# A change to a kernel

A Trainium2 kernel in raw Bass. Each change is traced through the code before it is run; then its result is given, and at the end why.

## The inputs

From the reference program:

~~~python
kernel_name = 'mk_gnn_preln_d4_gnn_r8_78c9fd'
~~~

The reference program's inputs, by name, type and shape:

~~~text
x: float32 [6250, 64]
src: int32 [206250]
dst: int32 [206250]
edge_type_16: int32 [206250]
edge_type_32: int32 [206250]
edge_weight: float32 [206250]
L1_gnn_beta: float32 [2]
L2_gnn_weight: float32 [16, 64, 64]
L3_gnn_basis: float32 [30, 64, 64]
L3_gnn_coeff: float32 [32, 30]
L3_gnn_self_weight: float32 [64, 64]
L3_gnn_bias: float32 [64]
~~~

## The kernel

This version passes the check below. Parts that the changes do not touch are left out, as marked.

~~~python
import concourse.bass as bass
from concourse import mybir
from contextlib import ExitStack
F32 = mybir.dt.float32
BF16 = mybir.dt.bfloat16
I32 = mybir.dt.int32
ALU = mybir.AluOpType
ACT = mybir.ActivationFunctionType
AX = mybir.AxisListType.X
P = 128
ITEMS = 6
RING = 6
LONG = 12
THREE = 3
CREDIT = 16
D = 64
ROW = D + 1
# ... lines 18 to 29 left out
        self.last = nodes - (self.blocks - 1) * P
# ... lines 31 to 50 left out
        self.rest, at = {}, 0
# ... lines 52 to 61 left out
    def __init__(self, n, last, spare=0):
        self.n, self.last, self.spare = n, last, spare
# ... lines 64 to 67 left out
        self.rnd, self.slot = g // RING, g % RING
        self.two, self.three = g % 2, g % 3
class Piece:
    def __init__(self, rnd, slot):
        self.g, self.slot, self.two = rnd * TURNS + slot, slot, slot % 2
def gnn_program(nc, x, src, dst, type_a, type_b, weight, beta, w_a, basis, coeff, w_self, bias, out):
    pl = Plan(x.shape[0], src.shape[0], w_a.shape[0], coeff.shape[0], basis.shape[0])
    NB, LANES, COLS, NI, NG = pl.blocks, pl.lanes, pl.cols, pl.items, pl.groups
    CH = pl.stage
# ... lines 77 to 88 left out
    with ctx:
        def sb(name, shape, dt=F32):
            return ctx.enter_context(nc.sbuf_tensor(name, shape, dt))
        def sem(name):
            return ctx.enter_context(nc.semaphore(name))
# ... lines 94 to 106 left out
        wgt_c, pos_c, tmp_c, earlier = zcol(3), zcol(5), zcol(6), zcol(7)[0:NB, :]
# ... lines 108 to 174 left out
        before = sb("before", [P, P])
# ... lines 176 to 180 left out
        zeros = sb("zeros", [P, P])
# ... lines 182 to 209 left out
        rows_flat = Z[:, 2 * NB * D + NB * ROW:2 * NB * D + NB * ROW + RING * ITEMS * ROW]
# ... lines 211 to 221 left out
        hot_t = sb("hot_t", [P, RING, ITEMS, P], BF16)
# ... lines 223 to 225 left out
        hot_cols += [hot_t.rearrange("p s j e -> p (s j e)")[:, k * COLS:(k + 1) * COLS] for k in range(2)]
        local_t = hot_t.rearrange("p s j e -> p (s j e)")[:, 0:(FULL_TURNS + 1) * P].rearrange("p (c l) -> p c l", l=P)
        less_ident_b = sb("less_ident_b", [P, P], BF16)
        less_lane = sb("less_lane", [P, 1])
        score = sb("score", [P, 3, ITEMS])
        diagonal = sb("diagonal", [P, 2, ITEMS, P], BF16)
        prod = sb("prod", [P, 2, ITEMS, D])
        run = sb("run", [P, RING * ITEMS], BF16)
# ... lines 234 to 236 left out
        reached = hot_t[0:NB, :, :, :].rearrange("p s j n -> p (s j n)")
        shifted = sb("shifted", [P, 2, ITEMS])
# ... lines 239 to 244 left out
        ps = ctx.enter_context(nc.psum_tensor("ps", [P, 8, 512], F32))
        pbig, prow, p_max, p_sum = ps[:, 0:4, :], ps[:, 4:6, :], ps[:, 6, :], ps[:, 7, :]
        p_v = pbig[:, 0:2, :]
        numbers_2, numbers_7 = ps[:, 2, 0:P], ps[:, 7, 0:P]
        dot = ps[:, 2, P:P + 2 * ITEMS].rearrange("p (s j) -> p s j", s=2)
# ... lines 250 to 265 stand in the diff
        p_rank = pbig.rearrange("p (s a) c -> p s (a c)", s=2)
        loaded_dst, loaded_src, loaded_w, loaded_types = sem("loaded_dst"), sem("loaded_src"), sem("loaded_w"), sem("loaded_types")
        loaded_basis, loaded_small = sem("loaded_basis"), sem("loaded_small")
        iota_made, consts_made = sem("iota_made"), sem("consts_made")
        relw_made, relw_kept, relw_stored = sem("relw_made"), sem("relw_kept"), sem("relw_stored")
        pads_made, pads_stored = sem("pads_made"), sem("pads_stored")
# ... lines 272 to 298 left out
        blk_turned, ht_kept = sem("blk_turned"), sem("ht_kept")
        self_made, part_made, part_kept = sem("self_made"), sem("part_made"), sem("part_kept")
# ... lines 301 to 304 left out
        local_loaded = [sem("local_loaded0"), sem("local_loaded1")]
        hot_t_made, pen_made, fallen = sem("hot_t_made"), sem("pen_made"), sem("fallen")
        hot_f_made = sem("hot_f_made")
        factor_kept = sem("factor_kept")
        dst_rows, multiplied, dotted, scored, scored_b = sem("dst_rows"), sem("multiplied"), sem("dotted"), sem("scored"), sem("scored_b")
# ... lines 310 to 315 stand in the diff
        EDGE, AGNN, PLAIN = "edge", "agnn", "plain"
        class Pass:
            def __init__(self, kind, every, gather, column=0, table=None):
                self.p = every
                self.kind, self.column, self.table = kind, column, table
                self.every = every * NG
                self.gather = gather * NG
# ... lines 323 to 325 left out
            def gathers(self, at):
                return self.nth * -(-(NG - at.slot) // RING) + at.rnd
# ... lines 328 to 330 left out
        def packed(at, j):
            two = at.known[j // 2]
            return (two - (two >> 12) * 4096, two >> 12)[j % 2]
        def first_place(at):
            return packed(at, 0).with_bounds(min_val=0, max_val=(NB - 1) * ROW)
        def offset_of(at, j):
            return packed(at, j).with_bounds(min_val=0, max_val=j * ROW) if j else 0
# ... lines 338 to 341 left out
        def run_pass(eng, steps, count=NG, blocks=None):
            low, high = min(o for o, _ in steps), max(o for o, _ in steps)
            first = -low + RING
            assert first + RING * pl.loops + high <= count
            def turn(i):
                for off, step in steps:
                    if 0 <= i + off < count:
                        step(At(i + off))
            for i in range(-high, first):
                turn(i)
            for t in range(pl.loops):
                for k in range(RING):
                    turn(first + t * RING + k)
                    for step in blocks.get(k, ()):
                        step(Rank(t, t * RING + (RING - 1)))
            for j, i in enumerate(range(first + RING * pl.loops, count - low)):
                turn(i)
                for r, k in pl.rest.get(j, ()):
                    for step in blocks.get(k, ()):
                        step(Rank(r, pl.whole_by(r) - 1, r - pl.loops + 1))
            for r in pl.ends_last:
                for k in range(RING):
                    for step in blocks.get(k, ()):
                        step(Rank(r, NG - 1, r - pl.loops + 1))
# ... lines 366 to 372 left out
        WIDTH = {2: 256, 3: 512}
# ... lines 374 to 401 left out
        def _(sp):
# ... lines 403 to 406 left out
            for to, given, loaded in ((dst_c, dst, loaded_dst), (wgt_c, weight, loaded_w), (src_c, src, loaded_src),
                                      (typ_c, type_a, loaded_types), (typ_b, type_b, loaded_types)):
                laned = given[0:whole].rearrange("(p c) -> p c", c=COLS)
                for start, end in LANE_CUTS:
                    sp.dma_start(to[start:end, :], laned[start:end, :]).then_inc(loaded, 16)
                if pl.left:
                    sp.dma_start(to[pl.full:P, 0:pl.left], given[whole:].unsqueeze(0)).then_inc(loaded, 16)
                if pl.left and given is weight:
                    sp.dma_start(wgt_c[pl.full:P, pl.left:COLS], weight[0:COLS - pl.left].unsqueeze(0)).then_inc(loaded_w, 16)
            sp.wait_ge(pads_made, 1)
            sp.dma_start(bins_dst.rearrange("(p k n) f -> p k (n f)", p=P, n=PADS),
                         pads[:, :].unsqueeze(1).to_broadcast([P, NI // PADS, PADS * FIELDS])).then_inc(pads_stored, 16)
            sp.dma_start(basis_sb, basis.rearrange("b i o -> b (i o)")).then_inc(loaded_basis, 16)
            sp.dma_start(coeff_t[:, :], coeff.rearrange("r b -> b r"), allow_slow_non_contiguous=True).then_inc(loaded_basis, 16)
            sp.dma_start(bias_sb[:, :], bias.unsqueeze(0).to_broadcast([P, D])).then_inc(loaded_small, 16)
            sp.dma_start(beta_sb[:, :], beta.unsqueeze(0).to_broadcast([P, 2])).then_inc(loaded_small, 16)
# ... lines 423 to 456 left out
            def chunk(every, c, s, size):
                sp.wait_ge(pen_made, done(every + (c - 1) * RING - 1))
                sp.dma_start(local_row[:, s, 0:size], locals_[bass.ds(c * CHUNK, size)].unsqueeze(0).to_broadcast([P, size])).then_inc(local_loaded[s], 16)
            def first_chunks(every):
                sp.wait_ge(pen_made, done(every - 1))
                for s in range(2):
                    sp.dma_start(local_row[:, s, :], locals_[s * CHUNK:(s + 1) * CHUNK].unsqueeze(0).to_broadcast([P, CHUNK])).then_inc(local_loaded[s], 16)
# ... lines 464 to 505 left out
        def _(pool):
# ... lines 507 to 517 left out
            def scatter(n, s):
                pool.wait_ge(staged[s], (n + 1) * 16)
                for c in range(CH):
                    run, last = c // THREE, c % THREE == THREE - 1 or c == CH - 1
                    if last and run:
                        pool.wait_ge(scattered[s][(run - 1) % 2], (n * RUN_COLS[(run - 1) % 2] + sum(RUNS[(run - 1) % 2:run:2])) * 16)
                    elif last and n + s:
                        pool.wait_ge(scattered[1 - s][LAST_RUN], (n + s) * RUN_COLS[LAST_RUN] * 16)
                    nc.gpsimd.indirect_dma_start(
                        bins_dst, bass.IndirectOffsetOnAxis(ap=slot_d[0:LANES, s, c, FIELDS:FIELDS + 1], axis=0),
                        slot_d[0:LANES, s, c, 0:FIELDS], None).then_inc(scattered[s][run % 2], 16)
# ... lines 529 to 535 left out
            def gather(ps_):
                used = msg_made if ps_.scaled else summed
                width = ROW if ps_.softmax else D
                for g in range(NG):
                    at, ago = At(g), At(g - 1) if g else None
                    pool.wait_ge(used, done(g + (ps_.gather if ps_.scaled else ps_.every) - RING))
                    for j in range(ITEMS):
                        if j == THREE - 1 and ago:
                            pool.wait_ge(gathered[ago.slot], (ps_.gathers(ago) + 1) * (16 * THREE))
                        if j == ITEMS - 1:
                            pool.wait_ge(half_gathered[at.slot], (ps_.gathers(at) + 1) * (16 * THREE))
                        nc.gpsimd.indirect_dma_start(
                            rows[:, at.slot, j, 0:width], None, ps_.table,
                            bass.IndirectOffsetOnAxis(ap=pdi[:, g * ITEMS + j, ps_.column:ps_.column + 1], axis=0)).then_inc(
                                (half_gathered if j < THREE else gathered)[at.slot], 16)
# ... lines 551 to 559 left out
        def _(act):
            for s in (hot_t_made, pen_made, fallen, keep_made, exp_made):
                act.sem_inc(s, CREDIT + NG)
# ... lines 563 to 568 left out
            for k in range(8):
                act.wait_ge(relw_made, k + 1)
                nc.scalar.copy(relw_sb[:, k * 512:(k + 1) * 512], p_rel[k % 2]).then_inc(relw_kept, 1)
# ... lines 572 to 576 left out
            def work(ps_):
                e = ps_.every
                def penalty(at):
                    act.wait_ge(local_loaded[at.part], 16 * ((ps_.p - 1) * LOADS[at.part] + at.turn + 1))
                    nc.scalar.activation(pen_t[:, at.slot, :], local_row[:, at.part, at.slot * ITEMS * P:(at.slot + 1) * ITEMS * P],
                                         ACT.Abs, bias=less_lane[:, 0:1], scale=BIG).then_inc(pen_made, 1)
                def narrow_hots(at):
                    act.wait_ge(pen_made, done(e + at.g))
                    nc.scalar.activation(hot_t[:, at.slot, :, :].rearrange("p j e -> p (j e)"), pen_t[:, at.slot, :], ACT.Relu,
                                         bias=ones[:, 0:1], scale=-1.0 / BIG).then_inc(hot_t_made, 1)
                def exponentials(at):
                    act.wait_ge(shift_made, done(e + at.g))
                    nc.scalar.activation(msg[:, at.two, :, D], shifted[:, at.two, :], ACT.Exp)
                    nc.scalar.activation(p_exp[:, at.two, :], shifted[:, at.two, :], ACT.Exp).then_inc(exp_made, 1)
                def falls(at):
                    act.wait_ge(risen, done(e + at.g))
                    nc.scalar.activation(fall[:, at.two, :], rise[:, at.three, :], ACT.Relu, scale=-1.0).then_inc(fallen, 1)
# ... lines 594 to 599 stand in the diff
                    nc.scalar.activation(blk_sq, from_, ACT.Square, scale=scale, accum_out=to).then_inc(blk_root, 1)
                    act.wait_ge(blk_root, root_of(p, at, k + 1))
                def sums_root(at):
                    act.wait_ge(blk_step(1), step_of(p, at, 1))
                    nc.scalar.activation(blk_c[:, 0:1], blk_c[:, 0:1], ACT.Sqrt).then_inc(blk_root, 1)
# ... lines 605 to 616 left out
                def turned_kept(at):
                    act.wait_ge(blk_turned, block_of(p, at) + 1)
                    act.wait_ge(part_made, part_of(p, at, 0))
                    nc.scalar.copy(ht[:, :], p_turn[p]).then_inc(ht_kept, 1)
                def part_copied(c):
                    def one(at):
# ... lines 623 to 626 left out
                        to = stg[p - 2][spare_of(at)][:, c * WIDTH[p]:(c + 1) * WIDTH[p]]
                        nc.scalar.copy(to, p_part[p][c % len(p_part[p])]).then_inc(part_kept, 1)
                    return one
                def idle(at):
                    pass
                steps, blocks = [], {}
                if ps_.softmax:
# ... lines 634 to 640 stand in the diff
                elif p == 1:
                    blocks = {0: [length(3, 0)]}
                elif p == 2:
                    blocks = {0: [deviation(7, 0)], 1: [turned_kept]}
                    for c in range(PARTS[p]):
# ... lines 646 to 650 left out
                run_pass(act, steps, blocks=blocks)
# ... lines 652 to 657 left out
            for given, rels in ((w_a, pl.rel_a), (rel_w, pl.rel_b), (w_self.unsqueeze(0), 1)):
# ... lines 659 to 671 left out
        def _(dve):
            for s in (factor_kept, hot_f_made, msg_made, added):
                dve.sem_inc(s, CREDIT)
            for s in (multiplied, dotted, scored, group_max, max_made, top_made, risen, shift_made, scored_b):
                dve.sem_inc(s, CREDIT + NG)
# ... lines 677 to 702 left out
            v.tensor_scalar(lane_64[:, :], lane[:, 0:1], -64.0, None, ALU.add)
# ... lines 704 to 708 left out
            v.memset(zeros[:, :], 0.0)
# ... lines 710 to 713 left out
            link(v.tensor_tensor(last_key[:, :], last_key[:, :], lane[:, 0:1], ALU.add))
# ... lines 715 to 751 left out
            with dve.If(is_wide == 1):
                dve.wait_ge(hot_col_used, WIDE_AT + CREDIT)
                dve.wait_ge(loaded_src, EACH)
                for k, (keys, less) in enumerate(((src_c, out_w), (dst_c, in_w))):
# ... lines 756 to 759 left out
                    with dve.Fori(0, NB) as b:
                        turn = k * NB + b
                        with dve.Fori(0, P) as n:
# ... lines 763 to 765 left out
                            v.tensor_tensor(tmp_c, tmp_c, wgt_c, ALU.add).then_inc(joined, 1)
                            v.tensor_scalar(node_no[:, 0:1], node_no[:, 0:1], 1.0, None, ALU.add).then_inc(numbered, 1)
# ... lines 768 to 773 left out
                        v.reduce_max(block_max[:, :], p_max[:, 0:P], AX).then_inc(block_max_made, 1)
                        dve.wait_ge(block_max_made, turn + 1)
                        dve.wait_ge(node_max_spread, turn + 1)
                        v.tensor_copy(node_max[:, :], p_max[:, 0:P]).then_inc(node_max_kept, 1)
                        dve.wait_ge(node_max_kept, turn + 1)
                        v.tensor_scalar(run_max[:, bass.ds(b, 1)], block_max[:, :], 1.0, None, ALU.mult)
                        with dve.Fori(0, P) as n:
# ... lines 781 to 784 left out
                            v.tensor_scalar(node_no[:, 1:2], node_no[:, 1:2], 1.0, None, ALU.add).then_inc(numbered_2, 1)
                            v.tensor_tensor(less, less, tmp_c, ALU.subtract).then_inc(lessened, 1)
# ... lines 787 to 800 left out
            v.tensor_scalar(bin_half[:, :], bin_key[:, :], 0.5, None, ALU.add).then_inc(keys_made, 1)
# ... lines 802 to 804 left out
            v.tensor_scalar(precedes[:, :], p_col[0:NB, P:P + NB], bin_half[:, 0:1], None, ALU.is_gt).then_inc(items_made, 1)
# ... lines 806 to 809 left out
            for part, (start, end) in enumerate(zip([0] + pl.ends, pl.ends)):
# ... lines 811 to 820 left out
                v.tensor_tensor(from_low[:, 0:n], earlier[:, cut], from_low[:, 0:n], ALU.subtract).then_inc(from_made, 1)
# ... lines 822 to 880 left out
            def piece(at):
                cols = bass.ds(at.g * PC, PC)
                dve.wait_ge(piece_used, at.g + 1)
                v.tensor_tensor(high_hot[:, at.two, :, :], iota_ps[:, 0:NB].unsqueeze(1).to_broadcast([P, PC, NB]),
                                high_c[:, cols].unsqueeze(2).to_broadcast([P, PC, NB]), ALU.is_equal).then_inc(high_made, 1)
# ... lines 886 to 888 left out
                v.tensor_tensor(parted[:, at.slot, 0:PC * 3 * NB].rearrange("p (c k b) -> p c k b", c=PC, k=3),
                                high_hot[:, at.two, :, :].unsqueeze(2).to_broadcast([P, PC, 3, NB]),
                                exp_3[:, :, cols].rearrange("p k c -> p c k").unsqueeze(3).to_broadcast([P, PC, 3, NB]),
# ... lines 892 to 895 left out
            for k in range(1, 3):
                link(v.tensor_tensor(out_sum[:, :], p_sum[:, k * NB:(k + 1) * NB], out_sum[:, :], ALU.add))
            v.memset(x_sb[:, :, :], 0.0).then_inc(x_cleared, 1)
            def bc(col, n=D):
                return col.unsqueeze(2).to_broadcast([P, NB, n])
            def layer_norm():
                link(v.reduce_sum(col_a[:, :], x_sb[:, :, :], AX))
                link(v.tensor_scalar(col_a[:, :], col_a[:, :], 1.0 / D, None, ALU.mult))
                link(v.tensor_tensor(h_sb[:, :, :], x_sb[:, :, :], bc(col_a[:, :]), ALU.subtract))
                link(v.tensor_tensor(sq[:, :, :], h_sb[:, :, :], h_sb[:, :, :], ALU.mult))
                link(v.reduce_sum(col_a[:, :], sq[:, :, :], AX))
                ask(v.tensor_scalar(col_a[:, :], col_a[:, :], 1.0 / D, LN_EPS, ALU.mult, ALU.add))
# ... lines 908 to 910 left out
            def clear_run():
                link(v.memset(run[:, :], -BIG))
            def work(ps_):
# ... lines 914 to 919 left out
                def one_hots(at):
                    nodes = items(ps_.local, at).unsqueeze(2).to_broadcast([P, ITEMS, P])
                    every = (numbers_2 if ps_.softmax else numbers_7).unsqueeze(1).to_broadcast([P, ITEMS, P])
                    if ps_.softmax:
                        v.tensor_tensor(hot_f[:, at.two, :, :], every, nodes, ALU.is_equal).then_inc(hot_f_made, 1)
                    else:
                        dve.wait_ge(summed, done(e + at.g - 3))
                        v.tensor_tensor(hot_d[:, at.three, :, :], every, nodes, ALU.is_equal).then_inc(hot_f_made, 1)
                    if ps_.kind == EDGE:
                        v.tensor_copy(p_factor[:, at.three, :], items(pdf[:, :, 3], at)).then_inc(factor_kept, 1)
                def multiply(at):
                    dve.wait_ge(gathered[at.slot], (ps_.gathers(at) + 1) * (16 * THREE))
                    if at.g < 3:
                        dve.wait_ge(dst_rows, done(e + at.g))
                    v.tensor_tensor(prod[:, at.two, :, :], rows[:, at.slot, :, 0:D], p_row[:, at.two, :, :],
                                    ALU.mult).then_inc(multiplied, 1)
                def dot_products(at):
                    dve.wait_ge(multiplied, done(e + at.g))
                    v.reduce_sum(dot[:, at.two, :], prod[:, at.two, :, :], AX).then_inc(dotted, 1)
                def scores(at):
                    dve.wait_ge(dotted, done(e + at.g))
                    v.tensor_tensor(score[:, at.three, :], dot[:, at.two, :], rows[:, at.slot, :, D], ALU.mult).then_inc(scored, 1)
                def diagonals(at):
                    dve.wait_ge(scored, done(e + at.g))
                    v.tensor_tensor(diagonal[:, at.two, :, :], ident_ps.unsqueeze(1).to_broadcast([P, ITEMS, P]),
                                    score[:, at.three, :].unsqueeze(2).to_broadcast([P, ITEMS, P]), ALU.mult).then_inc(scored_b, 1)
                def group_maxima(at):
                    dve.wait_ge(spread, done(e + at.g))
                    v.reduce_max(gmax[:, at.two, :].rearrange("p (a j) -> p a j", a=2),
                                 p_v[:, :, 0:HALF * P].rearrange("p a (j e) -> p a j e", j=HALF), AX).then_inc(group_max, 1)
                def run_at(at, k):
                    k = (at.slot * ITEMS + k) % (RING * ITEMS)
                    return run[:, k:k + 1]
                def new_maxima(at):
                    o = at.slot * ITEMS
                    dve.wait_ge(group_max, done(e + at.g))
                    v.tensor_tensor_scan(run[:, o:o + ITEMS], items(fresh_b[:, 0, :], at), gmax[:, at.two, :], run_at(at, -1),
                                         ALU.add, ALU.max).then_inc(max_made, 1)
                def tops(at):
                    o = at.slot * ITEMS
                    back = slice(o + ITEMS - 2, o - 1 if o else None, -1)
                    dve.wait_ge(max_made, done(e + at.g))
                    v.tensor_tensor_scan(run[:, back], items(fresh_b[:, 1, :], at)[:, 0:ITEMS - 1], run[:, back], run_at(at, ITEMS - 1),
                                         ALU.add, ALU.max).then_inc(top_made, 1)
                def rises(at):
                    dve.wait_ge(top_made, done(e + at.g))
                    v.tensor_tensor(rise[:, at.three, :], run_at(at, -1), run_at(at, 0), ALU.subtract).then_inc(risen, 1)
                def less_maxima(at):
                    dve.wait_ge(edge_max, done(e + at.g))
                    v.tensor_tensor(shifted[:, at.two, :], score[:, at.three, :], p_max[:, 0:ITEMS], ALU.subtract).then_inc(shift_made, 1)
                def messages(at):
                    if ps_.softmax:
                        dve.wait_ge(exp_made, done(e + at.g))
                        to, factor = msg[:, at.two, :, :], p_exp[:, at.two, :]
                    else:
                        to, factor = msg_d[:, at.three, :, :], p_factor[:, at.three, :]
                        dve.wait_ge(gathered[at.slot], (ps_.gathers(at) + 1) * (16 * THREE))
                        v.tensor_copy(to[:, :, D], items(pdf[:, :, 2], at))
                        dve.wait_ge(factor_kept, done(at.g))
                    v.tensor_tensor(to[:, :, 0:D], rows[:, at.slot, :, 0:D],
                                    factor.unsqueeze(2).to_broadcast([P, ITEMS, D]), ALU.mult).then_inc(msg_made, 1)
                def sums_added(at):
                    dve.wait_ge(added, done(e + at.g - 1))
                    read_places(dve, at, 1)
# ... lines 984 to 990 stand in the diff
                    return x_flat[:, bass.ds(rank.n * D, D)]
                def whole(rank):
                    rank.place = rank.n * ROW
                    dve.wait_ge(added, done(e + rank.last))
                    return acc[:, bass.ds(rank.place, D)], acc[:, bass.ds(rank.place + D, 1)]
                def cleared(rank, k):
                    of_block = acc[:, bass.ds(rank.place, ROW)]
# ... lines 998 to 1001 left out
                def less_mean(rank, k):
                    then(rank, k, v.reduce_sum(blk_c[:, 1:2], blk_x, AX))
                    then(rank, k + 1, v.tensor_scalar(blk_c[:, 1:2], blk_c[:, 1:2], 1.0 / D, None, ALU.mult))
                    then(rank, k + 2, v.tensor_scalar(blk_h, blk_x, blk_c[:, 1:2], None, ALU.subtract))
                def row_free(rank):
                    dve.wait_ge(table_stored, (rank.n * 16 if not rank.spare else 0) + table_stores(p))
                def with_factor(rank, k, column):
                    then(rank, k, v.tensor_scalar(blk_c[:, 3:4], blk_c[:, 3:4], NORM_EPS, None, ALU.max))
                    then(rank, k + 1, v.reciprocal(blk_c[:, 3:4], blk_c[:, 3:4]))
                    then(rank, k + 2, v.tensor_scalar(tabs[:, rank.spare, D:ROW], blk_c[:, 3:4], beta_sb[:, column:column + 1], None, ALU.mult))
                def unit_row(rank, k):
                    to = [part[:, bass.ds(rank.place, D)] for part in unit_parts]
                    then(rank, k, v.tensor_scalar(blk_h, tabs[:, rank.spare, 0:D], blk_c[:, 3:4], None, ALU.mult))
                    then(rank, k + 1, v.tensor_scalar(to[0], blk_h, 1.0, None, ALU.mult))
                    then(rank, k + 2, v.tensor_tensor(h_rest[:, :], blk_h, to[0], ALU.subtract))
                    then(rank, k + 3, v.tensor_scalar(to[1], h_rest[:, :], 1.0, None, ALU.mult))
                    then(rank, k + 4, v.tensor_tensor(to[2], h_rest[:, :], to[1], ALU.subtract))
                def three_parts(rank, k):
                    four = h_parts[:, :].rearrange("p (q f) -> p q f", f=D)
                    dve.wait_ge(blk_turned, block_of(p, rank))
                    then(rank, k, v.tensor_scalar(four[:, 0:3:2, :], blk_h.unsqueeze(1).to_broadcast([P, 2, D]), 1.0, None, ALU.mult))
                    then(rank, k + 1, v.tensor_tensor(h_rest[:, :], blk_h, four[:, 0, :], ALU.subtract))
                    then(rank, k + 2, v.tensor_copy(four[:, 1, :], h_rest[:, :]))
                    then(rank, k + 3, v.tensor_tensor(four[:, 3, :], h_rest[:, :], four[:, 1, :], ALU.subtract))
# ... lines 1026 to 1028 left out
                def edge_added(rank):
# ... lines 1030 to 1032 left out
                    then(rank, 3, v.scalar_tensor_tensor(out=blk_x, in0=sums, scalar=blk_c[:, 0:1], in1=x_of(rank),
                                                         op0=ALU.mult, op1=ALU.add))
# ... lines 1035 to 1047 left out
                def agnn_mean(rank, to):
# ... lines 1049 to 1051 left out
                    then(rank, 3, v.tensor_scalar(to, sums, 0.0, blk_c[:, 0:1], ALU.max, ALU.mult))
# ... lines 1053 to 1061 left out
                def agnn_added(rank):
                    agnn_mean(rank, blk_h)
                    then(rank, 4, v.tensor_tensor(blk_x, x_of(rank), blk_h, ALU.add))
# ... lines 1065 to 1074 left out
                def plain_added(rank):
                    sums, _ = whole(rank)
                    then(rank, 1, v.tensor_tensor(blk_x, x_of(rank), sums, ALU.add))
                    less_mean(rank, 2)
                    then(rank, 5, v.tensor_tensor(x_of(rank), blk_x, bias_sb[:, :], ALU.add))
                    cleared(rank, 6)
                def self_sums(rank):
                    dve.wait_ge(self_made, rank.n + 1)
                    then(rank, 13, v.tensor_tensor(x_of(rank), x_of(rank), p_self, ALU.add))
                def plain_mean(rank):
# ... lines 1085 to 1087 left out
                    then(rank, 3, v.scalar_tensor_tensor(out=x_of(rank), in0=sums, scalar=blk_c[:, 0:1], in1=x_of(rank),
                                                         op0=ALU.mult, op1=ALU.add))
                def idle(at):
# ... lines 1091 to 1096 left out
                def direct_sums(at):
                    dve.wait_ge(added, done(e + at.g - 1))
                    read_places(dve, at, 1)
                    dve.wait_ge(summed, done(e + at.g))
                    of_blocks = acc[:, bass.ds(first_place(at), PAIR)]
                    v.scalar_tensor_tensor(out=of_blocks, in0=of_blocks, scalar=1.0, in1=p_pair[:, at.three, :],
                                           op0=ALU.mult, op1=ALU.add).then_inc(added, 1)
                if ps_.kind == PLAIN:
                    run_pass(dve, [(1, one_hots), (-2, direct_sums)], blocks=blocks)
                elif ps_.kind == EDGE:
                    dve.wait_ge(table_made, 1)
# ... lines 1108 to 1116 stand in the diff
            link(v.tensor_tensor(w_f32, w_f32, w_parts[:, 0, :], ALU.subtract))
            link(v.tensor_copy(w_parts[:, 1, :], w_f32))
            link(v.tensor_tensor(w_parts[0:D, 2, :], w_f32[0:D, :], w_parts[0:D, 1, :], ALU.subtract))
            link(v.tensor_copy(w_parts[D:P, 2, :], w_parts[D:P, 0, :]))
            v.engine_nop().then_inc(weights_split, 1)
# ... lines 1122 to 1152 left out
        def _(pe):
            pe.sem_inc(summed, CREDIT)
            for s in (dst_rows, spread, edge_max):
                pe.sem_inc(s, CREDIT + NG)
            for s in (part_made, blk_turned):
                pe.sem_inc(s, 1)
            mm = nc.tensor.matmul
            pe.wait_ge(consts_made, 1)
            pe.sem_inc(hot_col_used, CREDIT)
            def counts(start, end):
                for b in range(start, end):
                    pe.wait_ge(hot_col_made, b + 1)
                    for c in range(0, COLS, 512):
                        n = min(512, COLS - c)
                        last = mm(p_count[:, c:c + n], one_col[:, NB - 1 - b:2 * NB - 1 - b], hot_cols[b % TURNED][:, c:c + n],
# ... lines 1168 to 1171 left out
            for k in range(2):
                last = mm(p_max[0:1, k * P:(k + 1) * P], extremes[:, k:k + 1], ident[:, :], start=True, stop=True)
# ... lines 1174 to 1176 left out
            mm(p_max[:, 2 * P:2 * P + 1], ones[0:1, :], spread_of[0:1, 0:1], start=True, stop=True).then_inc(guard_spread, 1)
# ... lines 1178 to 1181 left out
            with pe.If(is_wide == 1):
                with pe.Fori(0, 2 * NB) as b:
                    pe.wait_ge(cand_made, b + 1)
                    mm(p_max[:, 0:P], cand[:, :], ident[:, :], start=True, stop=True).then_inc(cand_turned, 1)
                    pe.wait_ge(block_max_made, b + 1)
                    mm(p_max[:, 0:P], block_max[:, 0:1].to_broadcast([P, P]), ident[:, :],
# ... lines 1188 to 1190 left out
            mm(p_col[0:NB, P:P + NB], bin_key[:, 0:1].to_broadcast([NB, NB]), ident[0:NB, 0:NB], start=True, stop=True).then_inc(keys_spread, 1)
            pe.wait_ge(items_made, 1)
            mm(p_col[0:NB, 1:2], precedes[:, :], ones[0:NB, 0:1], start=True, stop=True)
            mm(p_col[0:NB, 0:1], precedes[:, :], bin_items[:, :], start=True, stop=True).then_inc(first_col_made, 1)
            for part, (start, end) in enumerate(zip([0] + pl.ends, pl.ends)):
                pe.wait_ge(from_made, part + 1)
                begin, n = start * 2 * CH, (end - start) * 2 * CH
                for b in range(NB):
# ... lines 1199 to 1203 left out
                    for c in range(0, n, 512):
                        k = min(512, n - c)
                        to = p_rank[:, turn % 2, c:c + k]
                        mm(to, marked_before[:, :], hot[:, begin + c:begin + c + k], start=True, stop=False)
                        mm(to, bin_rows[0:64 + NB, b:b + 1].to_broadcast([64 + NB, P]), from_high[0:64 + NB, c:c + k], start=False, stop=False)
                        last = mm(to, bin_rows[0:NB, b:b + 1].to_broadcast([NB, P]), from_low[:, c:c + k], start=False, stop=True)
                    last.then_inc(hot_col_used, 1)
                if part == 0:
                    pe.wait_ge(loaded_basis, 32)
                    for k in range(8):
                        if k >= 2:
                            pe.wait_ge(relw_kept, k - 1)
                        mm(p_rel[k % 2], coeff_t[:, :], basis_sb[:, k * 512:(k + 1) * 512],
# ... lines 1217 to 1219 left out
            mm(p_col[0:1, 2 * P:2 * P + NB], lane[0:NB, 0:1], rank_hot[:, :], start=True, stop=True)
            for c in range(CHUNKS):
                n = min(WIDE, NI - c * WIDE)
                last = mm(pbig[:, c, 0:n], ones_b[0:NB, :], reached[:, c * WIDE:c * WIDE + n], start=True, stop=True)
            last.then_inc(block_made, 1)
            pe.sem_inc(piece_used, TURNS)
            mm(iota_ps, ones[0:1, :], iota[0:1, 0:P], start=True, stop=True).then_inc(iota_spread, 1)
            mm(p_sum[:, 0:3 * NB], zeros[0:1, :], iota[0:1, 0:3 * NB], start=True, stop=False)
            def sum_piece(at):
                pe.wait_ge(piece_made, at.g + 1)
                for c in range(PC):
                    last = mm(p_sum[:, 0:3 * NB], low_hot[:, at.slot, c, :], parted[:, at.slot, c * 3 * NB:(c + 1) * 3 * NB],
                              start=False, stop=False)
                last.then_inc(piece_used, 1)
            run_pieces(pe, sum_piece)
            mm(p_sum[:, 0:3 * NB], zeros[0:1, :], iota[0:1, 0:3 * NB], start=False, stop=True).then_inc(out_summed, 1)
            def work(ps_):
                e = ps_.every
                def rows_of_destinations(at):
                    read_places(pe, at, ITEMS // 2)
                    pe.wait_ge(hot_t_made, done(e + at.g))
                    for j in range(ITEMS):
                        place = (first_place(at) + offset_of(at, j)).with_bounds(min_val=0, max_val=(NB - 1) * ROW)
                        for k, part in enumerate(unit_parts):
                            last = mm(p_row[:, at.two, j, :], hot_t[:, at.slot, j, :], part[:, bass.ds(place, D)],
                                      start=k == 0, stop=k == 2)
                    last.then_inc(dst_rows, 1)
                def spread_scores(at):
                    pe.wait_ge(scored_b, done(e + at.g))
                    for a in range(2):
                        mm(p_v[:, a, 0:HALF * P], less_ident_b[:, :], pen_t[:, at.slot, a * HALF * P:(a + 1) * HALF * P],
                           start=True, stop=False)
                        last = mm(p_v[:, a, 0:HALF * P], ones_b[:, :],
                                  diagonal[:, at.two, a * HALF:(a + 1) * HALF, :].rearrange("p j e -> p (j e)"),
                                  start=False, stop=True)
                    last.then_inc(spread, 1)
                def maxima_of_edges(at):
                    pe.wait_ge(top_made, done(e + at.g))
                    for j in range(ITEMS):
                        k = at.slot * ITEMS + j
                        last = mm(p_max[:, j:j + 1], hot_t[:, at.slot, j, :], run[:, k:k + 1], start=True, stop=True)
                    last.then_inc(edge_max, 1)
# ... lines 1262 to 1275 stand in the diff
                        pe.wait_ge(hot_f_made, done(e + at.g))
                    read_places(pe, at, ITEMS // 2)
                    pe.wait_ge(added, done(e + at.g - 3))
                    opened(p_pair[:, at.three, :])
                    if ps_.scaled:
                        pe.wait_ge(msg_made, done(ps_.gather + at.g))
                    else:
                        pe.wait_ge(gathered[at.slot], (ps_.gathers(at) + 1) * (16 * THREE))
                    for j in range(ITEMS):
                        given = msg_d[:, at.three, j, :] if ps_.scaled else rows[:, at.slot, j, :]
                        last = mm(p_pair[:, at.three, bass.ds(offset_of(at, j), ROW)], hot_d[:, at.three, j, :], given,
# ... lines 1287 to 1289 left out
                def turn_block(rank):
# ... lines 1291 to 1294 left out
                    for q in range(2):
                        last = nc.tensor.transpose(p_turn[p][:, q * P:(q + 1) * P], h_parts[:, q * P:(q + 1) * P], ident_b[:, :])
                    last.then_inc(blk_turned, 1)
                def product(to, col, n):
                    for part, q in enumerate((0, 0, 1)):
                        last = mm(to, ht[:, q * P:(q + 1) * P], w_parts[:, part, col:col + n],
                                  start=part == 0, stop=part == 2)
                    return last
                def idle(at):
# ... lines 1304 to 1307 left out
                def part_product(c):
                    n = len(p_part[p])
                    ago = n if c >= n else c + PARTS[p] - max(q for q in range(PARTS[p]) if q % n == c)
                    def one(rank):
                        pe.wait_ge(ht_kept, block_of(p, rank) + 1)
                        pe.wait_ge(part_kept, part_of(p, rank, c + 1 - ago))
                        product(p_part[p][c % len(p_part[p])], (p == 3) * pl.rel_a * D + c * WIDTH[p], WIDTH[p]).then_inc(part_made, 1)
                    return one
                blocks = {}
                if p in (2, 3):
                    blocks = {1: [turn_block], 2: [self_product] if p == 3 else []}
# ... lines 1319 to 1325 stand in the diff
                        pe.wait_ge(ones_set, 1)
                    run_pass(pe, [(0, sums_per_node), (-2, idle)], blocks=blocks)
                if p in (2, 3):
                    pe.wait_ge(part_kept, 1 + NB * PARTS[2] + (p == 3) * NB * PARTS[3])
            pe.wait_ge(x_cleared, 1)
# ... lines 1331 to 1364 left out
~~~

## The check

Each version is built for the chip and then run in the instruction-level simulator with its race detector on. The run must end, and the outputs must be finite and agree with the reference within bounds. A version can fail by a data race, a semaphore race, a deadlock, NaN or inf, wrong values, a read of memory that it has not written, or a refusal by the build. The simulator fills memory that was never written with NaN and refuses most reads of bytes that still belong to an earlier tile.

## Change 1, to the kernel above

~~~diff
--- before.py
+++ after.py
@@ -250,16 +250,16 @@
         gmax = ps[:, 2, P + 2 * ITEMS:P + 4 * ITEMS].rearrange("p (s j) -> p s j", s=2)
         ident_ps = ps[:, 2, 2 * P:3 * P]
         p_factor = ps[:, 7, P:P + 3 * ITEMS].rearrange("p (s j) -> p s j", s=3)
-        p_exp = ps[:, 6, P:P + 2 * ITEMS].rearrange("p (s j) -> p s j", s=2)
+        p_exp = ps[:, 6, ITEMS:3 * ITEMS].rearrange("p (s j) -> p s j", s=2)
         HALF = ITEMS // 2
         p_row = prow[:, :, 0:ITEMS * D].rearrange("p s (j f) -> p s j f", j=ITEMS)
-        p_items = {1: [ps[:, 7, 0:ITEMS * ROW], ps[:, 3, 0:ITEMS * ROW]], 2: [ps[:, 7, 0:ITEMS * ROW]]}
+        p_items = [ps[:, 7, 0:ITEMS * ROW], ps[:, 3, 0:ITEMS * ROW]]
         high_hot = pbig.rearrange("p (s a) c -> p s (a c)", s=2)[:, :, 0:PC * NB].rearrange("p s (c b) -> p s c b", c=PC)
         iota_ps = ps[:, 6, 0:P]
         block_ps = pbig.rearrange("p a c -> p (a c)")
-        p_col, p_turn = prow[:, 1, :], {2: ps[:, 3, P:2 * P].bitcast(BF16), 3: ps[:, 6, 0:P].bitcast(BF16)}
+        p_col, p_turn = prow[:, 1, :], {2: ps[:, 6, P:2 * P].bitcast(BF16), 3: ps[:, 6, 0:P].bitcast(BF16)}
         p_self = ps[:, 6, 2 * P:2 * P + D]
-        p_part = {2: [ps[:, 3, 2 * P:4 * P]], 3: [ps[:, c, :] for c in range(3)]}
+        p_part = {2: [ps[:, 6, 2 * P:4 * P]], 3: [ps[:, c, :] for c in range(3)]}
         p_pair = ps[:, 3:6, 0:ITEMS * ROW]
         p_count = block_ps[0:NB, 0:COLS]
         p_rel = ps[0:pl.rel_b, 4, :], ps[0:pl.rel_b, 7, :]
@@ -310,6 +310,7 @@
         spread, group_max, max_made, top_made, risen = sem("spread"), sem("group_max"), sem("max_made"), sem("top_made"), sem("risen")
         keep_made, edge_max, shift_made, exp_made = sem("keep_made"), sem("edge_max"), sem("shift_made"), sem("exp_made")
         msg_made, summed = sem("msg_made"), sem("summed")
+        tile_cleared = sem("tile_cleared")
         added = sem("added")
         def done(n):
             return n + 1 + CREDIT
@@ -594,6 +595,11 @@
                 def factors(at):
                     act.wait_ge(fallen, done(e + at.g))
                     nc.scalar.activation(keep[:, at.slot, :], fall[:, at.two, :], ACT.Exp, scale=-1.0).then_inc(keep_made, 1)
+                def tile_clear(at):
+                    if at.g > 1:
+                        act.wait_ge(added, done(e + at.g - 2))
+                        nc.scalar.copy(p_items[at.two].rearrange("p (j f) -> p j f", j=ITEMS),
+                                       zeros[:, 0:ROW].unsqueeze(1).to_broadcast([P, ITEMS, ROW])).then_inc(tile_cleared, 1)
                 p = ps_.p
                 def squares(at, from_, to, scale, k):
                     act.wait_ge(blk_root, root_of(p, at, k))
@@ -634,7 +640,7 @@
                     act.wait_ge(units_made, p)
                     act.wait_ge(local_stored, LOCAL_STORES)
                     steps += [(3, penalty), (3, narrow_hots), (-1, falls), (-1, factors), (-1, exponentials),
-                              (-2 if p == 2 else -3, idle)]
+                              (-1, tile_clear), (-3, idle)]
                 steps += [(RING - 1, idle), (-2, idle)]
                 if p == 0:
                     blocks = {0: [sums_root], 1: [deviation(6, 1)], 2: [length(9, 3)]}
@@ -984,7 +990,7 @@
                     dve.wait_ge(summed, done(e + at.g))
                     of_blocks = acc[:, bass.ds(first_place(at), PAIR)]
                     v.scalar_tensor_tensor(out=of_blocks, in0=of_blocks, scalar=keep[:, at.slot, :],
-                                           in1=p_items[p][at.slot % len(p_items[p])], op0=ALU.mult, op1=ALU.add).then_inc(added, 1)
+                                           in1=p_items[at.two], op0=ALU.mult, op1=ALU.add).then_inc(added, 1)
                 p = ps_.p
                 x_flat = Z[:, 0:NB * D]
                 def x_of(rank):
@@ -1108,9 +1114,8 @@
                     dve.wait_ge(table_stored, 16)
                     run_pass(dve, [(1, one_hots), (0, messages), (-2, direct_sums)], blocks=blocks)
                 else:
-                    late = -2 if p == 2 else -3
                     steps = [(0, multiply), (0, dot_products), (0, scores), (0, diagonals), (-1, group_maxima), (-1, new_maxima),
-                             (late, sums_added), (-1, tops), (-1, one_hots), (-1, rises), (-1, less_maxima), (-1, messages)]
+                             (-3, sums_added), (-1, tops), (-1, one_hots), (-1, rises), (-1, less_maxima), (-1, messages)]
                     run_pass(dve, steps, blocks=blocks)
             dve.wait_ge(weights_loaded, 96)
             link(v.tensor_copy(w_parts[:, 0, :], w_f32))
@@ -1262,14 +1267,17 @@
                 def opened(to):
                     mm(to, zeros_b[:, 0:P], zeros_b[:, 0:PAIR], start=True, stop=False)
                 def sums_per_item(at):
-                    to = p_items[p][at.slot % len(p_items[p])]
-                    pe.wait_ge(added, done(e + at.g - len(p_items[p])))
+                    to = p_items[at.two]
                     read_places(pe, at, ITEMS // 2)
-                    opened(to)
+                    if at.g < 2:
+                        pe.wait_ge(added, done(e + at.g - 2))
+                        opened(to)
+                    else:
+                        pe.wait_ge(tile_cleared, (p - 1) * (NG - 2) + at.g - 1)
                     pe.wait_ge(msg_made, done(ps_.gather + at.g))
                     for j in range(ITEMS):
                         last = mm(to[:, bass.ds(offset_of(at, j), ROW)], hot_f[:, at.two, j, :], msg[:, at.two, j, :],
-                                  start=False, stop=j == ITEMS - 1)
+                                  start=False, stop=at.g > 1 or j == ITEMS - 1, skip_group_check=at.g > 1)
                     last.then_inc(summed, 1)
                 def sums_per_node(at):
                     if not ps_.scaled:
@@ -1319,7 +1327,7 @@
                     for c in range(PARTS[p]):
                         blocks.setdefault(2 + c * 4 // PARTS[p], []).append(part_product(c))
                 if ps_.softmax:
-                    run_pass(pe, [(-2 if p == 2 else -3, idle), (-2, sums_per_item), (-1, maxima_of_edges), (0, spread_scores),
+                    run_pass(pe, [(-3, idle), (-2, sums_per_item), (-1, maxima_of_edges), (0, spread_scores),
                                   (2, rows_of_destinations)], blocks=blocks)
                 else:
                     if ps_.kind == PLAIN:
~~~

### Trace

1. The hunks in order.
 - Layout: `p_exp` moves within bank 6 from columns 128:140 to 6:18. `p_items` becomes two tiles (bank 7 and bank 3, columns 0:390) for both softmax passes. For p=2, `p_turn` moves from bank 3 to bank 6 (128:256) and `p_part[2]` from bank 3 to bank 6 (256:512).
 - Semaphore `tile_cleared` is new.
 - ACT: `tile_clear` writes zeros into `p_items[at.two]` for g > 1.
 - ACT steps: `(-1, tile_clear)` is added, and idle becomes -3 in both passes.
 - DVE: `sums_added` reads `p_items[at.two]`, at offset -3 in both passes.
 - PE: `sums_per_item` opens the tile only for g < 2. Later groups wait on `tile_cleared` and accumulate with `start=False`.
 - PE: the idle offset becomes -3.

2. Do the moved bytes overlap in bank 6? `p_max[:, 0:ITEMS]` is 0:6, `p_exp` is 6:18, `p_turn[2]` is 128:256, and `p_part[2]` is 256:512. They are disjoint. `iota_ps` (0:128) serves `piece` before the passes, and `p_max` already overwrote it. No byte is shared during pass 2. Bank sharing is taken up in step 7.

3. Does accumulation without `start` add correctly? For g=0 and g=1 of each pass, `opened(to)` runs a zero matmul with `start=True` over PAIR columns of bank 7, then bank 3. The Trainium skill's PSUM page says this sets the written bits and that ACT writes leave them alone. At g=2 ACT has zeroed bank 7 and the bits are still set, so six products add onto zero. A `start=True` that writes a tile's own columns between ACT's clear and the sums would spoil that. In pass 2 the old `p_turn` and `p_part` were in bank 3 and are now gone from it. The other printed softmax matmuls go to banks 0, 1 (`p_v`), 4, 5 (`p_row`) and 6. The sums therefore stay right.

4. `tile_cleared` counts: NG-2 increments come per pass. In pass 1, g=2 waits for 1, g=3 for 2, and g=NG-1 for NG-2. In pass 2, g=2 waits for (NG-2)+1. ACT alone increments, in order, so each wait names one increment. The count matches.

5. Can the clear race with its reader, or deadlock? `tile_clear(g)` waits `added` at `done(e + at.g - 2)`, so DVE has finished reading that tile. DVE turn g+1 runs `sums_added(g-2)` before `less_maxima(g)` and `messages(g)`. ACT turn g+1 runs `exponentials(g)` and then the clear. PE uses the tile at turn g+2. For g=2: DVE turn 3 adds group 0, whose `summed` PE posted at turn 2; ACT clears in turn 3; PE sums group 2 in turn 4. No cycle appears. For g<2 the wait `done(e + at.g - 2)` covers the previous pass's last groups.

6. Operands: `zeros[:, 0:ROW]` is fp32 SBUF from an early DVE memset, broadcast with step 0, and the output is fp32 PSUM. Both are legal for ACT. The -3 offset in pass 2 gives `first` = 9, which pass 1 already used with the same NG. `whole` waits on `rank.last` = 6t+5, while by turn 9+6t `sums_added` has reached 6+6t. These close.

7. Bank 6 in pass 2: which engines touch it, and in what order? Before the change, one chain owned it. PE `maxima_of_edges(g)` posts `edge_max`. DVE `less_maxima(g)` reads `p_max`. ACT writes `p_exp`. DVE `messages(g)` reads `p_exp`. PE `maxima_of_edges(g+1)` then waits `top_made(g+1)`, which DVE posts after `messages(g)`. Every access was ordered. Now PE also writes bank 6 with `turn_block` and `part_product`, and ACT reads it in `turned_kept` and `part_copied`.

8. Follow a middle turn i of pass 2 whose k is 2. PE issues `sums_per_item(i-2)`, `maxima_of_edges(i-1)`, `spread_scores(i)`, `rows_of_destinations(i+2)`, then `part_product`. The last waits `ht_kept` (copied by ACT in the k=1 block) and `part_kept` of the previous product. Does any of this wait for DVE `less_maxima(i-1)` or `messages(i-1)`?
 - `spread_scores(i)` waits `scored_b(i)`, which DVE posts at offset 0, at the start of turn i. That is before `less_maxima(i-1)` in the same turn.
 - `rows_of_destinations(i+2)` waits `hot_t_made(i+2)`, which ACT issued at turn i-1.
 - `ht_kept` came one turn earlier.
 - For the block's first product, `part_kept` belongs to an earlier block.

 So PE may write `ps[:, 6, 256:512]` while DVE reads `ps[:, 6, 0:6]`, while ACT writes `p_exp`, or while DVE reads `p_exp` in `messages(i-1)`. All use 128 partitions, hence the same quadrants.

9. The timing favours the overlap. `edge_max(i-1)` releases DVE's read just as PE moves on to spread, rows and product, while DVE and ACT still have to run `less_maxima`, `exponentials` and `messages`.

10. The other direction: ACT `part_copied` in turn i's block reads bank 6. PE `maxima_of_edges(i)` in turn i+1 waits only on `top_made(i)`, whose DVE predecessors reach ACT only through `exp_made(i-1)`, issued before that copy. The `tile_cleared` wait of `sums_per_item(i-1)` also names an ACT step before the block. The pair is unordered unless unseen lines add a wait. Lines 623 to 626 are left out, but a wait there on ACT would not hold back PE.

11. Is bank sharing enough when the bytes are disjoint? The skill's PSUM page states that two engines in one bank and quadrant at once raise `PSUM_COLLISION`, disjoint columns included. The check counts unordered bank conflicts as races. Previously bank 3 was private to these products in pass 2.

12. Weighing: the clearing scheme, its counts, the written bits and the offsets hold. The fault is that in pass 2 bank 6 is written by PE `part_product` with no order against DVE and ACT accesses to `p_max` and `p_exp`, and is read by ACT `part_copied` against `maxima_of_edges`. The forecast is a bank conflict reported as a data race. The remaining doubt is how finely the detector treats banks.

Verdict before the run: it fails with a data race (chance of passing: 27 in 100).

### Result

The version failed with a data race.

~~~text
PsumBankConflict: PSUM bank conflict (core 0): PE WRITE(ps) and the earlier Activation READ(ps) both use PSUM bank 6, partitions 0-31, and nothing orders them: the earlier instruction is Activation instruction #2381 and engine PE is only synchronized with Activation instructions through #2380.
Prior Instruction I-43392 : ACT TensorCopy wait:S[part_made]>=1 out=[dt.bfloat16@ht_set:[[256, 128], [1, 256]]] in=[dt.bfloat16@ps_set+6400:[[8192, 128], [1, 256]]]  update:S[ht_kept]++1
Current Instruction I-179682 :  PE Matmult wait:S[top_made]>=581 out=[dt.float32@ps_set+3072:[[4096, 128], [1, 1]]] in=[dt.bfloat16@run_set+24:[[36, 128], [1, 1]], dt.bfloat16@hot_t_set+3072:[[4608, 128], [1, 128]]] start_tensor_calc=True stop_tensor_calc=True tile_size=(128, 128) tile_position=(0, 0) 
~~~

## Trying a fix

Steps 7 and 10 found the shared bank. The earlier ACT read is `turned_kept` (offset 6400 bf16: column 128, bank 6); the PE write is `maxima_of_edges` at slot 4, which waits only `top_made` 581. PE needs waits on `ht_kept` and `part_kept` after its block writes, and on `msg_made` before them.

~~~diff
--- before.py
+++ after.py
@@ -1265,4 +1265,6 @@
                         last = mm(p_max[:, j:j + 1], hot_t[:, at.slot, j, :], run[:, k:k + 1], start=True, stop=True)
                     last.then_inc(edge_max, 1)
+                def messages_done(at):
+                    pe.wait_ge(msg_made, done(ps_.gather + at.g))
                 def opened(to):
                     mm(to, zeros_b[:, 0:P], zeros_b[:, 0:PAIR], start=True, stop=False)
@@ -1304,4 +1306,6 @@
                         last = nc.tensor.transpose(p_turn[p][:, q * P:(q + 1) * P], h_parts[:, q * P:(q + 1) * P], ident_b[:, :])
                     last.then_inc(blk_turned, 1)
+                    if p == 2:
+                        pe.wait_ge(ht_kept, block_of(p, rank) + 1)
                 def product(to, col, n):
                     for part, q in enumerate((0, 0, 1)):
@@ -1321,4 +1325,6 @@
                         pe.wait_ge(part_kept, part_of(p, rank, c + 1 - ago))
                         product(p_part[p][c % len(p_part[p])], (p == 3) * pl.rel_a * D + c * WIDTH[p], WIDTH[p]).then_inc(part_made, 1)
+                        if p == 2:
+                            pe.wait_ge(part_kept, part_of(p, rank, c + 1))
                     return one
                 blocks = {}
@@ -1329,5 +1335,5 @@
                 if ps_.softmax:
                     run_pass(pe, [(-3, idle), (-2, sums_per_item), (-1, maxima_of_edges), (0, spread_scores),
-                                  (2, rows_of_destinations)], blocks=blocks)
+                                  (2, rows_of_destinations), (-1, messages_done if p == 2 else idle)], blocks=blocks)
                 else:
                     if ps_.kind == PLAIN:
~~~

`messages_done` orders the reads of `p_max` and both uses of `p_exp` before PE's block writes; the waits on `ht_kept` and `part_kept` order ACT's reads before the next `maxima_of_edges`. Turn i of DVE and ACT needs nothing from PE turn i+1, so no cycle shows. The risk is the left-out placement of `part_copied`: were it a turn later, PE would deadlock. The likely same placement makes a pass probable. Chance of passing: 77 in 100.

The patched version passed the check.

The run confirms that the new waits close the reported conflict and bring no deadlock; the patched version was not run on a chip. It cures the fault, keeping both item tiles and the clearing on ACT. In pass 2 PE gives up running past ACT's copies, even into `sums_per_item`, which does not touch bank 6. No run tested a hunk alone, and the placement of `part_copied` was guessed at left-out lines.

## Why change 1 failed

The deciding rule, in the message and the Trainium skill's PSUM page, is that two engines sharing a bank and quadrant must be ordered, even at disjoint columns. Before the change, `p_turn[2]` and `p_part[2]` sat in bank 3, apart from pass 2's item tile and maxima. On a chip, accesses that overlap in time raise `PSUM_COLLISION` and can return wrong data.

The trace in hindsight. The forecast was right. Step 10 decided it; it named `part_copied` as the ACT reader, while the message names the sibling read in `turned_kept`, which step 7 had listed. Step 5's last sentence claims too much: for g=0, `done(e + at.g - 2)` stops at the previous pass's last group but one. The last group is covered by the `scored_b` wait in `spread_scores(0)`, which PE runs earlier and which DVE posts after finishing the previous pass. Step 10's claim that DVE reaches ACT "only through `exp_made(i-1)`" rests partly on left-out block steps; for this pair the message shows only that PE was not synchronized with the copy. Step 12's doubt is settled as to columns: the detector reports disjoint columns of one bank as a conflict. The pairs of steps 8 and 9, `part_product` against DVE reads and ACT writes in bank 6, were not reported, and no run shows them alone; in the patched version `messages_done` orders them.

To carry over. When a PSUM buffer moves into a bank that another chain uses, check that every pair of accesses by two engines to that bank and quadrant is ordered by a wait or a chain of waits, even where the columns are disjoint. Follow each wait to the exact instruction it covers, since a wait that reaches only the instruction before the conflicting access does not cover that access.
